# A change to a kernel

A Trainium2 kernel in raw Bass. Each change is traced through the code before it is run; then its result is given, and at the end why.

## The inputs

From the reference program:

~~~python
kernel_name = 'mk_xattn_seq_d4_seqx_r8_1d9a0a'
~~~

The reference program's inputs, by name, type and shape:

~~~text
x: float32 [16, 128, 256]
ctx_2048: float32 [16, 128, 256]
mask_1x1xSxS2_fc1: float32 [1, 1, 128, 128]
mask_Bx1xSxS2_ff1: float32 [16, 1, 128, 128]
L0_xattn_ln1_s: float32 [256]
L0_xattn_ln1_b: float32 [256]
L0_xattn_w_qkv: float32 [256, 768]
L0_xattn_b_qkv: float32 [768]
L0_xattn_w_ao: float32 [256, 256]
L0_xattn_b_ao: float32 [256]
L0_xattn_ln2_s: float32 [256]
L0_xattn_ln2_b: float32 [256]
L0_xattn_w_q: float32 [256, 256]
L0_xattn_b_q: float32 [256]
L0_xattn_w_kv: float32 [256, 512]
L0_xattn_b_kv: float32 [512]
L0_xattn_w_co: float32 [256, 256]
L0_xattn_b_co: float32 [256]
L0_xattn_ln3_s: float32 [256]
L0_xattn_ln3_b: float32 [256]
L0_xattn_w1: float32 [256, 1024]
L0_xattn_b1: float32 [1024]
L0_xattn_w2: float32 [1024, 256]
L0_xattn_b2: float32 [256]
L1_xattn_Wqkv0: float32 [3072, 128]
L1_xattn_Wqkv1: float32 [3072, 128]
L1_xattn_Winj0: float32 [3072, 128]
L1_xattn_Winj1: float32 [3072, 128]
L1_xattn_Wo: float32 [128, 1024]
L1_xattn_bo: float32 [128]
L1_xattn_r_w_bias: float32 [16, 64]
L2_xattn_Wq: float32 [16, 128]
L2_xattn_bq: float32 [16]
L2_xattn_Wk: float32 [16, 128]
L2_xattn_bk: float32 [16]
L2_xattn_Wv: float32 [128, 128]
L2_xattn_bv: float32 [128]
L3_xattn_theta_w: float32 [64, 128]
L3_xattn_theta_b: float32 [64]
L3_xattn_phi_w: float32 [64, 128]
L3_xattn_phi_b: float32 [64]
L3_xattn_g_w: float32 [64, 128]
L3_xattn_g_b: float32 [64]
L3_xattn_w_w: float32 [128, 64]
L3_xattn_w_b: float32 [128]
L3_xattn_bn_gamma: float32 [128]
L3_xattn_bn_beta: float32 [128]
L3_xattn_bn_mean: float32 [128]
L3_xattn_bn_var: float32 [128]
~~~

## The kernel

This version passes the check below. Parts that the changes do not touch are left out, as marked.

~~~python
from contextlib import ExitStack
import numpy as np
import concourse.bass as bass
from concourse import mybir
F32 = mybir.dt.float32
F32R = mybir.dt.float32r
ALU = mybir.AluOpType
ACT = mybir.ActivationFunctionType
AX = mybir.AxisListType
P = 128
B = 16
D = 256
# ... lines 13 to 21 left out
class Event:
    def __init__(self, ctx, nc, name, per, unit=1, credit=1):
        self.sem = ctx.enter_context(nc.semaphore(name))
        self.per, self.unit, self.credit = per * unit, unit, credit
    def at(self, i, k=0):
        return self.sem, (i + 1) * self.per + (k + 1) * self.unit
class Banks:
    def __init__(self, ctx, nc, tag, names, banks):
        n = len(banks)
        assert len(names) % n == 0
        self.place = {name: (k % n, k // n) for k, name in enumerate(names)}
# ... lines 33 to 37 left out
    def free(self, name, i):
        j, k = self.place[name]
        return self.out_ev[j].at(i, k - 1)
    def full(self, name, i):
        j, k = self.place[name]
        return self.full_ev[j].at(i, k)
# ... lines 44 to 46 left out
    def fills(self, name):
        return self.full_ev[self.place[name][0]].sem
    def reads(self, name):
        return self.out_ev[self.place[name][0]].sem
# ... lines 51 to 57 left out
ROWS = {n: k * D for k, n in enumerate(("bv0", "bao", "bcv", "bco", "b2", "bvpg"))}
def program(nc, x, ctx_in, ctxT, smask, cmask, cols_in, rows_in, wqkv_in, wao_in, wq_in, wkv_in, wco_in,
            w1_in, w2_in, wz_in, wi_in, wo_in, wqk2_in, wvpg_in, theta_in, ww_in, out, dbg=None, phases="ABC"):
    with ExitStack() as ctx:
# ... lines 62 to 64 left out
        xs = sb("xs", [P, B, D])
# ... lines 66 to 88 left out
        if dbg is not None:
            s_dbg = ctx.enter_context(nc.semaphore("s_dbg"))
            block = nc.Block()
            with block:
                @block.sync
                def _(sp):
                    sp.dma_start(dbg.rearrange("b p d -> p b d"), xs[:, :, :]).then_inc(s_dbg, 16)
                    sp.wait_ge(s_dbg, 16)
def layer0(nc, v):
    (psum, xs, ident, mean_w, cols, half_neg, col) = (v[n] for n in (
        "psum", "xs", "ident", "mean_w", "cols", "half_neg", "col"))
# ... lines 100 to 102 left out
    NB = 2
# ... lines 104 to 110 left out
    with ExitStack() as ctx:
# ... lines 112 to 116 left out
        def event(name, per, unit=1, credit=1):
            e = Event(ctx, nc, name, per, unit, credit)
# ... lines 119 to 170 left out
        PLACE = {name: (k % 2, k // 2) for k, (name, _) in enumerate(FILLED)}
# ... lines 172 to 176 left out
        def free(name, i):
            bank, k = PLACE[name]
            return lin_out[bank].at(i - OFF[name], k - 1)
        def full(name, i):
            bank, k = PLACE[name]
            return lin_full[bank].at(i - OFF[name], k)
# ... lines 183 to 195 left out
        def start(bank):
            order = [n for n, _ in FILLED if PLACE[n][0] == bank]
            return len(order) + next(g * len(order) + k for g in range(BODIES) for k, n in enumerate(order)
# ... lines 199 to 205 left out
        rstd_done = [event(f"rstd{k}_done", 1) for k in range(3)]
# ... lines 207 to 252 left out
        def of_pair(event, i, p, a, u, per=1):
# ... lines 254 to 260 left out
            return event.at(at[0], at[1] // per)
# ... lines 262 to 268 left out
        def early_inputs(s):
            return (ub[:, :, :] if s else xs[:, 0:NB, :]).rearrange("p b (c l) -> p c b l", c=2)
        block = ctx.enter_context(nc.Block())
        @block.sync
        def _(sp):
            for e in events:
                if e not in lin_full and e not in lin_out:
                    sp.nop().then_inc(e.sem, e.credit * e.per)
            for bank in range(2):
                sp.nop().then_inc(lin_full[bank].sem, start(bank))
                sp.nop().then_inc(lin_out[bank].sem, start(bank))
            def load_x(i):
                sp.dma_start(x_in[:, :, :], v["x"].rearrange("b s d -> s b d")[:, bass.ds(i * NB, NB), :])\
                    .then_inc(input_in.sem, 16)
            def load_ctx(i):
                sp.dma_start(cT[:, :, :], v["ctxT"].rearrange("(c p) t -> p c t", c=2)[:, :, bass.ds(i * TOK, TOK)])\
                    .then_inc(ctxT_in.sem, 16)
            def load_mask(i):
                sp.dma_start(cross_mul[:, :, :], v["cmask"].rearrange("b q k -> q b k")[:, bass.ds(i * NB, NB), :])\
# ... lines 288 to 292 left out
            def next_ctx(i):
                sp.wait_ge(*full("cv", i - 1))
# ... lines 295 to 313 left out
            for n, w in enumerate(raws):
# ... lines 315 to 324 left out
        def _(pool):
# ... lines 326 to 334 left out
            pool.affine_select(out=ident[:, :], in_=ident[:, :], compare_op=ALU.not_equal, fill=1.0, base=0,
                               pattern=[[-1, P]], channel_multiplier=1).then_inc(consts_made, 1)
            pool.affine_select(out=head_rows[:, :], in_=head_rows[:, :], compare_op=ALU.is_ge, fill=0.0, base=0,
                               pattern=[[-HD0, 8]], channel_multiplier=1).then_inc(ident_step, 1)
            pool.wait_ge(ident_step, 3)
            pool.affine_select(out=head_rows[:, :], in_=head_rows[:, :], compare_op=ALU.is_ge, fill=0.0,
# ... lines 341 to 343 left out
            def inverse_std(i, p, k):
# ... lines 345 to 348 left out
                pool.tensor_tensor(rstd[:, k, :], var_eps[:, k, :], half_neg[:, 0:NB], ALU.pow)\
                    .then_inc(rstd_done[k].sem, 1)
# ... lines 351 to 367 left out
            def early_rests():
                for n in (2, 3):
                    for k, (low, raw) in enumerate(zip(early(lows[n]), early(raws[n]))):
                        pool.wait_ge(early_hi, 4 * k + n + 1)
                        pool.tensor_tensor(low, raw, first_hi[:, n, 2 * k:2 * k + 2, :].bitcast(F32), ALU.subtract)
# ... lines 373 to 400 left out
        def _(pe):
            def bank(name, i):
                pe.wait_ge(*free(name, i))
# ... lines 404 to 422 left out
            def tokens_out(i, name, w, at, src, chunks, batches, g):
                ps = bank(name, i)
                for n, b in enumerate(batches):
# ... lines 426 to 439 left out
            def linear(i, g, name):
# ... lines 441 to 450 left out
                elif name == "q":
                    pe.wait_ge(*out("T0", i))
                    features_out(i, name, wqkv, 0, lnT[0], g)
                elif name == "k":
                    features_out(i, name, wqkv, D, lnT[0], g)
                elif name == "v":
                    tokens_out(i, name, wqkv, 2 * D, lnT[0], 2, both, g)
                elif name == "o":
                    tokens_out(i, name, wao, 0, oT[0], 2, both, g)
                elif name == "cq":
                    pe.wait_ge(*out("T1", i))
                    features_out(i, name, wq, 0, lnT[1], g)
                elif name == "ck":
                    pe.wait_ge(*ctxT_in.at(i))
                    features_out(i, name, wkv, 0, cT, g)
                elif name == "cv":
                    tokens_out(i, name, wkv, D, cT, 2, both, g)
                elif name == "co":
                    tokens_out(i, name, wco, 0, oT[1], 2, both, g)
                elif name[0] == "f":
# ... lines 471 to 474 left out
                elif g == R0 - 1:
# ... lines 476 to 578 left out
        def _(act):
            def affine(i, name, dsts, g):
                act.wait_ge(*full(name, i))
# ... lines 582 to 585 left out
            def hidden(i, g, f):
                name = f"f{f}"
                act.wait_ge(*full(name, i))
# ... lines 589 to 599 left out
            def read(i, g, name):
                if name[0] == "T":
                    k = int(name[1])
                    act.wait_ge(*full(("v", "cq", "f3")[k], i - 1))
                    affine(i, name, [(lnT[k][:, m, :], m, col("ln_b", 2 * k + m), col("ln_s", 2 * k + m))
                                     for m in range(2)], g)
                elif name in ("q", "cq"):
# ... lines 607 to 612 left out
                elif name in ("k", "ck"):
# ... lines 614 to 622 left out
            def copy_turned(a, i, u, ri, n):
# ... lines 624 to 627 left out
                nc.scalar.copy(ring_t[:, n % RE, :], turn_bank).then_inc(probsT_done.sem, 1)
            def early_rounding():
                act.wait_ge(l1_weights_in, 64)
                act.wait_ge(first_u_in, 16)
                for k in range(2):
                    for n, raw in enumerate(raws):
                        nc.scalar.copy(first_hi[:, n, 2 * k:2 * k + 2, :], early(raw)[k]).then_inc(early_hi, 1)
                    nc.scalar.copy(zu[0][:, k, :, :, :], early_inputs(k)).then_inc(early_zu_hi, 1)
# ... lines 636 to 691 left out
        def _(dve):
# ... lines 693 to 701 left out
            def normalise(i, p, k, src):
                dve.wait_ge(*rstd_done[k].at(i))
                dve.wait_ge(*full(f"T{k}", i - 1))
# ... lines 705 to 712 left out
            def spread_values(i, g, name, a, bias):
                if g == 0:
                    dve.wait_ge(vm_zeroed, a + 1)
                dve.wait_ge(*full(name, i))
# ... lines 717 to 723 left out
            def add_product(i, g, name, dst, src, k):
                dve.wait_ge(*full(name, i))
# ... lines 726 to 739 left out
            def gated(i, p, f):
                if f == 0:
                    dve.wait_ge(*full("y1", i - 1))
# ... lines 743 to 746 left out
            def output(i, g, b):
                name = f"y{b}"
                dve.wait_ge(*full(name, i))
                if b == 0:
                    dve.wait_ge(*residual_biased[2].at(i))
                read_out(name, nc.vector.scalar_tensor_tensor(
                    out=xs[:, bass.ds(i * NB + b, 1), :].rearrange("p a d -> p (a d)"), in0=lin(name)[:, 0:D],
                    scalar=0.5, in1=x_mlp[:, b, :], op0=ALU.mult, op1=ALU.add), g)
# ... lines 755 to 771 left out
            def divide(a, i, u, ri, n):
                b = u // QUAD
                dve.wait_ge(*pv_done.at(ri, n // QUAD))
                if u == 0:
                    dve.wait_ge(*(full("co", i - 1) if a else full("o", i - 1)))
# ... lines 777 to 816 left out
            def body(j, g):
# ... lines 818 to 831 left out
                pairs(output, -5, 0)
# ... lines 833 to 845 left out
                pairs(output, -5, 1)
# ... lines 847 to 884 left out
class Turns:
    def __init__(self, ctx, nc, tag, order, banks):
        self.place = {key: (k % 2, k // 2) for k, key in enumerate(order)}
# ... lines 888 to 892 left out
    def first(self, key):
        return self.place[key][1] == 0
    def free(self, key, i=0):
        j, k = self.place[key]
        assert k > 0
        return self.out_sem[j], k
    def full(self, key, i=0):
        j, k = self.place[key]
        return self.full_sem[j], k + 1
# ... lines 902 to 904 left out
    def fills(self, key):
        return self.full_sem[self.place[key][0]]
    def reads(self, key):
        return self.out_sem[self.place[key][0]]
# ... lines 909 to 911 left out
def third_stage(nc, v, ctx, late, joins):
    (psum, xs, ident, half_neg, col) = (v[n] for n in ("psum", "xs", "ident", "half_neg", "col"))
# ... lines 914 to 955 left out
    work = Turns(ctx, nc, "l2_work", order, [psum[:, 6 + j, :] for j in range(2)])
# ... lines 957 to 970 left out
    def sync(sp):
# ... lines 972 to 993 left out
        for n in range(HALVES):
            if n % 2 == 0 and n // 2 + 2 < ROUNDS:
                sp.wait_ge(*work.full(("b", n + 1)))
# ... lines 997 to 1030 left out
    def tensor(pe):
        mm = nc.tensor.matmul
        def take(key):
            if work.first(key):
                for w in joins["work_free"]:
                    pe.wait_ge(*w)
            else:
                pe.wait_ge(*work.free(key))
            return work.psum(key)
        def queries_keys(i):
# ... lines 1041 to 1047 left out
            for t in range(2):
                for b in range(G):
                    src = xs[:, i * G + b, :] if t == 0 else cg[i % 2][:, b, :]
                    last = mm(ps[b * QROWS:(b + 1) * QROWS, t * D:(t + 1) * D], wqk[:, t, :], src,
                              start=True, stop=True)
            last.then_inc(work.fills(("qk", i)), 1)
        def values(n, b):
# ... lines 1055 to 1059 left out
            last.then_inc(work.fills(key), 1)
# ... lines 1061 to 1075 left out
        def thetas(n):
# ... lines 1077 to 1080 left out
            last.then_inc(work.fills(("t", n)), 1)
        def gram(n):
# ... lines 1083 to 1089 left out
            last.then_inc(work.fills(("g", n)), 1)
# ... lines 1091 to 1107 left out
        def times_v(n):
# ... lines 1109 to 1112 left out
            elif n < HALVES - 1:
# ... lines 1114 to 1119 left out
        def heads(n):
# ... lines 1121 to 1124 left out
            last.then_inc(work.fills(("h", n)), 1)
# ... lines 1126 to 1152 left out
    def scalar(act):
        def read_queries_keys(i):
            act.wait_ge(*work.full(("qk", i)))
            if i > 0:
                act.wait_ge(scores_done, 4 * i)
            for t, bias in enumerate(("bq2", "bk2")):
                last = nc.scalar.activation(qk[:, t, :], work.psum(("qk", i))[:, t * D:(t + 1) * D], ACT.Identity,
                                            bias=col(bias))
            last.then_inc(work.reads(("qk", i)), 1)
# ... lines 1162 to 1171 left out
        def read_thetas(n):
            act.wait_ge(*work.full(("t", n)))
            if n > 0:
                act.wait_ge(maps_done, n)
            nc.scalar.activation(theta[:, :], work.psum(("t", n))[:, 0:D], ACT.Identity, bias=col("theta_b"))\
                .then_inc(work.reads(("t", n)), 1)
        def read_gram(n):
            act.wait_ge(*work.full(("g", n)))
            if n > 0:
                act.wait_ge(*work.full(("h", n - 1)))
            nc.scalar.activation(gT[:, :], work.psum(("g", n))[:, 0:CI], ACT.Identity, scale=1.0 / D)\
                .then_inc(work.reads(("g", n)), 1)
        def turned_out(n):
# ... lines 1185 to 1187 left out
            nc.scalar.copy(pT[:, 0, :], score_bank[n % 2][0]).then_inc(copied[0], 1)
        def read_heads(n):
            act.wait_ge(*work.full(("h", n)))
            if n > 1:
                act.wait_ge(maps_done, n - 1)
            nc.scalar.copy(hw[:, n % 2, :], work.psum(("h", n))[:, 0:P]).then_inc(work.reads(("h", n)), 1)
# ... lines 1194 to 1214 left out
    def vector(dve):
# ... lines 1216 to 1230 left out
        def read_values(n, b):
# ... lines 1232 to 1234 left out
            dve.wait_ge(*work.full(key))
            nc.vector.tensor_tensor(vpg[:, n % 2, b, :, :], work.psum(key).rearrange("p (j n) -> p j n", j=2),
                                    bvpg[:, :].unsqueeze(1).broadcast_to([P, 2, D]), ALU.add)\
                .then_inc(work.reads(key), 1)
        def add_x(n):
# ... lines 1240 to 1242 left out
            nc.vector.tensor_tensor(x2[:, n % 2, :, :], product(n), xs[:, 2 * n:2 * n + 2, :], ALU.add)\
                .then_inc(x2_made, 1)
        def output(n):
            if n == 0:
                dve.wait_ge(bn_step, 6)
            dve.wait_ge(maps_done, n + 1)
            dve.wait_ge(x2_biased, n + 1)
            if n >= 2:
                dve.wait_ge(out_written[n % 2], 16 * (n // 2))
            nc.vector.scalar_tensor_tensor(out=fin[:, n % 2, :, :], in0=last_map, scalar=bn[:, 2:3],
                                           in1=x2b[:, n % 2, :, :], op0=ALU.mult, op1=ALU.add).then_inc(out_made, 1)
        def step(n):
            more = n + 1 < HALVES
            if not more:
                turned_out(n)
                add_x(n)
                output(n - 1)
# ... lines 1260 to 1266 left out
            if n > 0:
                output(n - 1)
# ... lines 1269 to 1286 left out
def layers123(nc, v):
    (sb_, psum, xs, ident, mean_w, half_neg, col) = (v[n] for n in (
        "sb", "psum", "xs", "ident", "mean_w", "half_neg", "col"))
    (wz0_raw, wz1_raw, wi0_raw, wi1_raw, wzl0, wzl1, wil0, wil1, zu, first_hi) = (v[n] for n in (
        "wz0_raw", "wz1_raw", "wi0_raw", "wi1_raw", "wzl0", "wzl1", "wil0", "wil1", "zu", "first_hi"))
    NB = 2
# ... lines 1293 to 1297 left out
    with ExitStack() as ctx:
# ... lines 1299 to 1303 left out
        def event(name, per, unit=1):
            e = Event(ctx, nc, "l1_" + name, per, unit)
            events.append(e)
            return e
        def place(name, shape):
            with nc.sbuf_tensor(name + "_raw", shape, F32) as raw:
                pass
            return raw, sb(name, shape, F32R)
        late = {}
        def high(name, tenants):
            with ExitStack() as later:
                for n, *shape in tenants:
                    late[n] = later.enter_context(nc.sbuf_tensor(n, [P, *shape], F32))
            return sb(name, [P, 3 * NQ], F32R)
        wo_raw, wol = place("wol", [P, PAIRS, P])
        wz = [[high(f"wzh{c}", LATE_3[c]) for c in range(2)], [wzl0, wzl1]]
        wi = [[high(f"wih{c}", LATE_3[2 + c]) for c in range(2)], [wil0, wil1]]
        wo = [sb("woh", [P, PAIRS, P], F32R), wol]
        q = [sb(f"q{p}", [P, 2, NB, P], F32R) for p in ("h", "l")]
        k = [sb(f"k{p}", [P, 2, NB, P], F32R) for p in ("h", "l")]
        vs = sb("vs", [P, 2, NB, 2, 4 * HD1])
        prob = sb("prob", [P, RE, 2, BANK])
        pT = sb("pT", [P, NB, 2, BANK])
        aT = [sb(f"aT{p}", [P, 2, NB, D], F32R) for p in ("h", "l")]
        ub = v["ub"]
        y, ysq = (sb(f"l1_{n}", [P, NB, D]) for n in ("y", "ysq"))
        neg_max = sb("l1_neg_max", [P, RE, 2, 2])
        z_sum = sb("l1_z_sum", [P, RE, 2, 2])
        z_inv = sb("l1_z_inv", [P, RE, 2, 2])
        var_eps = sb("l1_var_eps", [P, 4])
        rstd = sb("l1_rstd", [P, 4])
        diag = ysq[:, :, :].rearrange("p b (h c) -> p (b h) c", h=2)
        score_bank = [[psum[:, 2 * b + h, :] for h in range(2)] for b in range(NB)]
        pv_bank = psum[:, 4, :]
        wo_bank = psum[:, 5, :]
# ... lines 1339 to 1344 stand in the diff
            if PARTS[n][0] == "v":
                return w[:, 2 * NQ + int(PARTS[n][1]) * D:2 * NQ + (int(PARTS[n][1]) + 1) * D]
            at = int(PARTS[n][2]) * P
            return w[:, 0:2 * NQ].rearrange("p (t c) -> p t c", t=2)[:, :, at:at + P]
        def rounded(name):
            n = "v" + name[1] if name[0] == "v" else "qk" + name[1]
            if n not in PARTS:
                return ()
            k = PARTS.index(n) + 1
            return ((z_lo_made, 2 * k), (i_lo_made, 2 * k)) if k <= AT_ONCE else ((lo_later, 4 * (k - AT_ONCE)),)
        def columns(s, wp, c, name):
            w = (wz, wi)[s][wp][c]
            if name[0] == "v":
                at = 2 * NQ + int(name[1]) * D
                return first_hi[:, 2 * s + c, 2:4, :].rearrange("p t c -> p (t c)") if (wp, name[1]) == (0, "0") \
                    else w[:, at:at + D]
            at = "qk".index(name[0]) * NQ + int(name[1]) * P
            return first_hi[:, 2 * s + c, "qk".index(name[0]), :] if (wp, name[1]) == (0, "0") else w[:, at:at + P]
        wo_hi, wo_lo, wo_in_place = (w[:, :, :].rearrange("p h o -> p (h o)") for w in (*wo, wo_raw))
        wo_in = sem("l1_wo_in")
        hi_made, z_lo_made, i_lo_made, wo_hi_made, wo_lo_made = (sem(n) for n in (
            "weights_hi_made", "z_weights_lo_made", "i_weights_lo_made", "wo_hi_made", "wo_lo_made"))
        z_hi_later, i_hi_later, lo_later = (sem(n) for n in (
            "z_weights_hi_later", "i_weights_hi_later", "weights_lo_later"))
        FILLS = [("q1", "k1", "v0b1"), ("q2", "k2", "v1b0"), ("q3", "k3", "v1b1", "mean"),
                 ("q4", "k4", "v2b0", "var"), ("q5", "k5", "v2b1"), ("q6", "k6", "v3b0", "inv0"),
                 ("q7", "k7", "inv1", "v3b1"), ("q0+", "k0+", "v0b0+")]
        T_Y, T_READ, T_DIAG, T_ZU = 1, 3, 4, 6
        AHEAD = ["q0", "k0", "v0b0"]
        names = AHEAD + [n for fills in FILLS for n in fills if n[-1] != "+"]
        made = [n for n in names if n[0] in "qkv" and n != "var"]
        split = [n for n in made if n[0] in "qk"]
        work = Banks(ctx, nc, "l1_work", names, [psum[:, 6 + j, :] for j in range(2)])
        events += work.full_ev + work.out_ev
        work_hi = event("work_hi", len(split))
        u_in = event("u_in", 1, 16)
        zu_hi = event("zu_hi", 2)
        zu_lo = event("zu_lo", 2)
        scores_done, max_done, exp_done, z_inv_done, probs_done, turned = (event(n, 2 * STEPS) for n in (
            "scores_done", "max_done", "exp_done", "z_inv_done", "probs_done", "turned"))
        copied = [event(f"pT{h}_copied", STEPS) for h in range(2)]
        pv_done = event("pv_done", PAIRS)
        aT_hi = event("aT_hi", PAIRS)
        aT_lo = event("aT_lo", PAIRS)
        wo_done = event("wo_done", PAIRS)
        y_done = event("y_done", 1)
        centred = event("centred", 1)
        squared = event("squared", 1)
        rstd_done = event("rstd_done", 1)
        diagonal = event("diagonal", 1)
        joins = {"work_free": [work.out(n, R1 - 1) for n in names[-2:]], "product_free": y_done.at(R1),
                 "scores_free": tuple(tuple(copied[h].at(R1 - 1, STEPS - NB + b) for h in range(2)) for b in range(NB))}
        work3, HALVES, sync3, gpsimd3, tensor3, scalar3, vector3 = third_stage(nc, v, ctx, late, joins)
        def fills(i, t, last):
            found = []
            for n in FILLS[t]:
                if n[-1] != "+":
                    found.append((n, i))
                elif not last:
                    found.append((n[:-1], i + 1))
            return found
        def is_made(name):
            return name in made
        def tile_of(name):
            if name[0] == "v":
                return vs[:, int(name[1]) % 2, int(name[3]), :, :].rearrange("p c f -> p (c f)")
            return [w[:, :, :, :].rearrange("p c b l -> p (c b l)") for w in (q if name[0] == "q" else k)]
        def behind(i, n, by):
            return (i, n - by) if n >= by else (i - 1, n - by + PAIRS)
        def rounds(eng, body, tail):
            for i in range(R1):
                body(i, first=i == 0, last=i == R1 - 1)
            tail(R1)
# ... lines 1418 to 1425 stand in the diff
            sp.dma_start(wo_raw[:, :, :], v["wo_in"].rearrange("(h r) o -> r h o", r=P)).then_inc(wo_in, 16)
            for i in range(1, R1):
                sp.wait_ge(*zu_lo.at(i - 1, 1))
                load_u(i)
            sync3(sp)
        @block.gpsimd
        def _(pool):
            def norm(i, t, h):
                pool.wait_ge(*z_inv_done.at(i, 2 * t + h))
                e = prob[:, t % RE, h, :].rearrange("p (t c) -> p t c", t=2)
                pool.tensor_tensor(e, e, z_inv[:, t % RE, h, :].unsqueeze(2).broadcast_to([P, 2, D]), ALU.mult)\
                    .then_inc(probs_done.sem, 1)
            scale_and_shift, norms3, bias3 = gpsimd3(pool)
            def inverse_std(i, name, bank=work):
                pool.wait_ge(*bank.out(name, i))
                pool.tensor_tensor(rstd[:, :], var_eps[:, :], half_neg[:, 0:4], ALU.pow).then_inc(rstd_done.sem, 1)
            def rest_part(n):
                for m, (hi, lo, raw) in enumerate(tensors[2:4]):
                    pool.wait_ge(hi_made, len(tensors) * n + m + 3)
                    pool.tensor_tensor(part(lo, n), part(raw, n), part(hi, n).bitcast(F32), ALU.subtract)\
                        .then_inc(i_lo_made, 1)
            def rest_later(n):
                for m, (hi, lo, raw) in enumerate(tensors):
                    pool.wait_ge((z_hi_later, i_hi_later)[m // 2], 2 * (n - AT_ONCE) + m % 2 + 1)
                    pool.tensor_tensor(part(lo, n), part(raw, n), part(hi, n).bitcast(F32), ALU.subtract)\
                        .then_inc(lo_later, 1)
            def body(i, first, last):
                for n in range(PAIRS):
                    for b in range(NB):
                        for h in range(2):
                            norm(i, NB * n + b, h)
# ... lines 1457 to 1463 stand in the diff
                norms3(0)
                for n in range(HALVES):
                    if n + 1 < HALVES:
                        norms3(n + 1)
                    if n == 1:
                        inverse_std(i, ("var",), work3)
                    bias3(n)
            for n in range(AT_ONCE):
                rest_part(n)
            pool.wait_ge(wo_hi_made, 1)
            pool.tensor_tensor(wo_lo, wo_in_place, wo_hi.bitcast(F32), ALU.subtract).then_inc(wo_lo_made, 1)
            rounds(pool, body, tail)
        @block.tensor
        def _(pe):
            mm = nc.tensor.matmul
            def project(i, name):
                ps = work.psum(name)
                if i == 0:
                    for w in rounded(name):
                        pe.wait_ge(*w)
                pe.wait_ge(*work.free(name, i))
                pe.wait_ge(*zu_lo.at(i, 1))
                for c in range(2):
                    o = ps[:, c * D:(c + 1) * D]
                    for s in range(2):
                        for wp, xp in ((0, 0), (0, 1), (1, 0)):
                            flags = {"start": (s, wp, xp) == (0, 0, 0), "stop": (s, wp, xp) == (1, 1, 0)}
                            w = columns(s, wp, c, name)
                            if name[0] in "qk":
# ... lines 1493 to 1495 left out
                last.then_inc(work.fills(name), 1)
# ... lines 1497 to 1536 left out
                            at = (2 * (n % 2) + h) * HD1
                            last = mm(pv_bank[h * HD1:(h + 1) * HD1, b * D:(b + 1) * D],
                                      vs[:, n // 2 % 2, b, kt, at:at + HD1], pT[:, b, h, kt * D:(kt + 1) * D],
                                      start=kt == 0, stop=kt == 1)
                last.then_inc(pv_done.sem, 1)
            def times_wo(i, pair):
                pe.wait_ge(*aT_lo.at(i, pair))
                if pair == 0:
                    pe.wait_ge(*y_done.at(i))
                for wp, ap in ((0, 0), (0, 1), (1, 0)):
                    last = mm(wo_bank, wo[wp][:, pair, :], aT[ap][:, pair % 2, :, :].rearrange("p b d -> p (b d)"),
                              start=(pair, wp, ap) == (0, 0, 0), stop=(pair, wp, ap) == (PAIRS - 1, 1, 0))
                last.then_inc(wo_done.sem, 1)
            queries_keys3, values3, scores3, step3, end3 = tensor3(pe)
            def mean(i, name, bank=work):
                pe.wait_ge(*bank.free(name, i))
                pe.wait_ge(*y_done.at(i))
                mm(bank.psum(name), mean_w[:, :], y[:, :, :].rearrange("p b d -> p (b d)"),
                   start=True, stop=True).then_inc(bank.fills(name), 1)
            def variance(i, name, bank=work):
                pe.wait_ge(*bank.free(name, i))
                pe.wait_ge(*squared.at(i))
                for j in range(4):
                    last = mm(bank.psum(name)[:, j:j + 1], ysq[:, j // 2, j % 2 * P:(j % 2 + 1) * P],
                              mean_w[:, 0:1], start=True, stop=True)
                last.then_inc(bank.fills(name), 1)
            def spread(i, name, b, bank=work):
                pe.wait_ge(*bank.free(name, i))
                pe.wait_ge(*diagonal.at(i))
                for j in range(2):
# ... lines 1567 to 1576 stand in the diff
                        variance(r, name)
                    else:
                        spread(r, name, int(name[3]))
            def body(i, first, last):
                for n in range(PAIRS):
                    f = fills(i, n, last)
                    scores(i, n, 0)
# ... lines 1584 to 1600 stand in the diff
                    values3(0, 1)
            def tail(i):
                times_v(i - 1, PAIRS - 2)
                turn(i - 1, PAIRS - 1, 0)
                turn(i - 1, PAIRS - 1, 1)
                times_wo(i - 1, PAIRS - 2)
                scores3(0)
                values3(1, 0)
                times_v(i - 1, PAIRS - 1)
                values3(1, 1)
                times_wo(i - 1, PAIRS - 1)
                for n in range(HALVES):
                    step3(n)
                    if n == 0:
                        mean(i, ("mean",), work3)
                    if n == 1:
                        variance(i, ("var",), work3)
                    if n == 2:
                        spread(i, ("inv0",), 0, work3)
                        spread(i, ("inv1",), 1, work3)
                end3()
            for name in AHEAD:
                project(0, name)
            rounds(pe, body, tail)
        @block.scalar
        def _(act):
            def exponentials(i, n, b, h):
                t = NB * n + b
                act.wait_ge(*max_done.at(i, 2 * t + h))
# ... lines 1630 to 1633 left out
                                                bias=neg_max[:, t % RE, h, qt:qt + 1],
                                                accum_out=z_sum[:, t % RE, h, qt:qt + 1])
                last.then_inc(exp_done.sem, 1)
            def copy_turned(i, n, b):
                act.wait_ge(*turned.at(i, 2 * (NB * n + b)))
                act.wait_ge(*pv_done.at(i, n - 1))
                nc.scalar.copy(pT[:, b, 0, :], score_bank[b][0]).then_inc(copied[0].sem, 1)
            def round_heads(i, n):
                act.wait_ge(*pv_done.at(i, n))
                act.wait_ge(*wo_done.at(i, n - 2))
                nc.scalar.copy(aT[0][:, n % 2, :, :].rearrange("p b d -> p (b d)"), pv_bank).then_inc(aT_hi.sem, 1)
            def round_work(i, name):
                act.wait_ge(*work.full(name, i))
                if name[0] == "q":
                    nc.scalar.activation(tile_of(name)[0], work.psum(name), ACT.Identity,
                                         bias=col("rwb", int(name[1]))).then_inc(work_hi.sem, 1)
                else:
                    nc.scalar.activation(tile_of(name)[0], work.psum(name), ACT.Identity, scale=SCALE)\
                        .then_inc(work_hi.sem, 1)
            def round_z(i):
                if not isinstance(i, int) or i > 0:
                    act.wait_ge(*work.full("v3b1", i - 1))
                nc.scalar.copy(zu[0][:, 0, :, :, :], xs[:, bass.ds(i * NB, NB), :].rearrange(
                    "p b (c l) -> p c b l", c=2)).then_inc(zu_hi.sem, 1)
            def round_u(i):
                act.wait_ge(*u_in.at(i - 1))
                nc.scalar.copy(zu[0][:, 1, :, :, :], ub[:, :, :].rearrange("p b (c l) -> p c b l", c=2))\
                    .then_inc(zu_hi.sem, 1)
            def round_part(n):
# ... lines 1663 to 1670 stand in the diff
                    exponentials(i, n, 0, 0)
                    exponentials(i, n, 0, 1)
                    if n >= 2 or not first:
                        round_heads(*behind(i, n, 2))
                    if f:
                        round_work(f[0][1], f[0][0])
                    exponentials(i, n, 1, 0)
                    if n >= 1 or not first:
                        copy_turned(*behind(i, n, 1), 0)
                    exponentials(i, n, 1, 1)
                    if f:
                        round_work(f[1][1], f[1][0])
                    if n >= 1 or not first:
                        copy_turned(*behind(i, n, 1), 1)
                    if n == T_ZU and not last:
                        round_z(i + 1)
                        round_u(i + 1)
                    if first:
                        for m in IN_TURN[n]:
                            round_later(m)
            read_queries_keys3, exponentials3, step3, end3 = scalar3(act)
            def tail(i):
                read_queries_keys3(0)
                round_heads(i - 1, PAIRS - 2)
                copy_turned(i - 1, PAIRS - 1, 0)
                copy_turned(i - 1, PAIRS - 1, 1)
                exponentials3(0, 0)
                round_heads(i - 1, PAIRS - 1)
                exponentials3(0, 1)
# ... lines 1700 to 1705 left out
            for n in range(1, AT_ONCE):
                round_part(n)
            act.wait_ge(wo_in, 16)
            nc.scalar.copy(wo_hi, wo_in_place).then_inc(wo_hi_made, 1)
            rounds(act, body, tail)
        @block.vector
        def _(dve):
# ... lines 1713 to 1726 left out
            def rest_heads(i, n):
                dve.wait_ge(*aT_hi.at(i, n))
                hi, lo = (w[:, n % 2, :, :].rearrange("p b d -> p (b d)") for w in aT)
                nc.vector.tensor_tensor(lo, pv_bank, hi.bitcast(F32), ALU.subtract).then_inc(aT_lo.sem, 1)
            def rest_work(i, name):
                if name[0] == "v":
                    dve.wait_ge(*work.full(name, i))
                    nc.vector.tensor_copy(tile_of(name), work.psum(name)).then_inc(work.reads(name), 1)
                    return
                dve.wait_ge(*work_hi.at(i, split.index(name)))
                hi, lo = tile_of(name)
                if name[0] == "q":
                    nc.vector.scalar_tensor_tensor(out=lo, in0=work.psum(name), scalar=col("rwb", int(name[1])),
                                                   in1=hi.bitcast(F32), op0=ALU.add, op1=ALU.subtract)\
                        .then_inc(work.reads(name), 1)
                else:
                    nc.vector.scalar_tensor_tensor(out=lo, in0=work.psum(name), scalar=SCALE, in1=hi.bitcast(F32),
                                                   op0=ALU.mult, op1=ALU.subtract).then_inc(work.reads(name), 1)
            def rest_z(i):
                dve.wait_ge(*zu_hi.at(i, 0))
                z = xs[:, bass.ds(i * NB, NB), :].rearrange("p b (c l) -> p c b l", c=2)
                nc.vector.tensor_tensor(zu[1][:, 0, :, :, :], z, zu[0][:, 0, :, :, :].bitcast(F32), ALU.subtract)\
                    .then_inc(zu_lo.sem, 1)
            def rest_u(i):
                dve.wait_ge(*zu_hi.at(i, 1))
                nc.vector.tensor_tensor(zu[1][:, 1, :, :, :], ub[:, :, :].rearrange("p b (c l) -> p c b l", c=2),
                                        zu[0][:, 1, :, :, :].bitcast(F32), ALU.subtract).then_inc(zu_lo.sem, 1)
            def residual(i):
                dve.wait_ge(*wo_done.at(i - 1, PAIRS - 1))
                for b in range(NB):
                    last = nc.vector.scalar_tensor_tensor(
                        out=y[:, b, :], in0=wo_bank[:, b * D:(b + 1) * D], scalar=col("bo"),
                        in1=xs[:, bass.ds((i - 1) * NB + b, 1), :].rearrange("p a d -> p (a d)"),
                        op0=ALU.add, op1=ALU.add)
                last.then_inc(y_done.sem, 1)
            maxima3, inverse_sums3, read_values3, step3, end3 = vector3(dve)
            def centre(i, name, bank=work):
                dve.wait_ge(*bank.full(name, i))
                yy = y[:, :, :].rearrange("p b d -> p (b d)")
                nc.vector.tensor_tensor(yy, yy, bank.psum(name), ALU.subtract).then_inc(bank.reads(name), 1)
                dve.wait_ge(*bank.out(name, i))
                nc.vector.tensor_tensor(ysq[:, :, :], y[:, :, :], y[:, :, :], ALU.mult).then_inc(squared.sem, 1)
            def read_variance(i, name, bank=work):
                dve.wait_ge(*bank.full(name, i))
                nc.vector.tensor_scalar(var_eps[:, :], bank.psum(name)[:, 0:4], EPS, None, ALU.add)\
                    .then_inc(bank.reads(name), 1)
            def make_diagonal(i):
                dve.wait_ge(*rstd_done.at(i))
                for j in range(4):
# ... lines 1776 to 1785 stand in the diff
                    dve.wait_ge(hi_made, len(tensors) * n + m + 1)
                    nc.vector.tensor_tensor(part(lo, n), part(raw, n), part(hi, n).bitcast(F32), ALU.subtract)\
                        .then_inc(z_lo_made, 1)
            def round_later(n):
                for hi, lo, raw in tensors[2:4]:
                    nc.vector.tensor_copy(part(hi, n), part(raw, n)).then_inc(i_hi_later, 1)
            def rests(found, first):
# ... lines 1793 to 1804 stand in the diff
                    maxima(i, n, 0, 0)
                    maxima(i, n, 0, 1)
                    maxima(i, n, 1, 0)
                    maxima(i, n, 1, 1)
                    inverse_sums(i, n, 0, 0)
                    inverse_sums(i, n, 0, 1)
                    if n >= 2 or not first:
                        rest_heads(*behind(i, n, 2))
                    rests(f[0:1], first)
                    if n >= 1 or not first:
                        copy_turned(*behind(i, n, 1), 0)
                    inverse_sums(i, n, 1, 0)
                    rests(f[1:2], first)
                    inverse_sums(i, n, 1, 1)
                    if n >= 1 or not first:
                        copy_turned(*behind(i, n, 1), 1)
# ... lines 1821 to 1833 stand in the diff
                read_values3(0, 0)
                copy_turned(i - 1, PAIRS - 1, 0)
                read_values3(0, 1)
                copy_turned(i - 1, PAIRS - 1, 1)
                maxima3(0, 0)
                maxima3(0, 1)
                inverse_sums3(0, 0)
                read_values3(1, 0)
                rest_heads(i - 1, PAIRS - 1)
                inverse_sums3(0, 1)
                read_values3(1, 1)
                residual(i)
                for n in range(HALVES):
                    step3(n)
                    if n == 0:
                        centre(i, ("mean",), work3)
                    if n == 1:
                        read_variance(i, ("var",), work3)
                    if n == 2:
                        make_diagonal(i)
                        output(i, ("inv0",), 0, bank=work3)
                        output(i, ("inv1",), 1, bank=work3)
                end3()
            rest_part(0)
            for name in AHEAD[:2]:
                rest_work(0, name)
            for n in range(1, AT_ONCE):
# ... lines 1861 to 1867 stand in the diff
    L0, L1, L2, L3 = ((lambda n, p=p: a[p + n]) for p in ("L0_xattn_", "L1_xattn_", "L2_xattn_", "L3_xattn_"))
    def quarters(x):
        return np.tile(np.concatenate([x, np.zeros_like(x)], axis=-1), 4)
    def padded(w):
        return np.concatenate([w, np.zeros_like(w)], axis=1)
    flat = {"ln_s": [L0("ln1_s"), L0("ln2_s"), L0("ln3_s")], "ln_b": [L0("ln1_b"), L0("ln2_b"), L0("ln3_b")],
            "bq0": [L0("b_qkv")[0:D]], "bk0": [L0("b_qkv")[D:2 * D]], "bcq": [L0("b_q")], "bck": [L0("b_kv")[0:D]],
            "b1": [L0("b1")], "bo": [L1("bo")], "rwb": [L1("r_w_bias").reshape(-1)], "bq2": [quarters(L2("bq"))],
            "bk2": [quarters(L2("bk"))], "theta_b": [L3("theta_b")] * 2, "w_b": [L3("w_b")], "gamma": [L3("bn_gamma")],
            "beta": [L3("bn_beta")], "bn_mean": [L3("bn_mean")], "bn_var": [L3("bn_var")]}
    cols = np.zeros((P, NCOLS), np.float32)
    for name, (at, n) in COLS.items():
        vec = np.concatenate(flat[name])
        if vec.size < P:
            vec = np.concatenate([vec, np.zeros(P - vec.size, np.float32)])
        cols[:, at:at + n] = vec.reshape(n, P).T
    rows = np.concatenate([L0("b_qkv")[2 * D:], L0("b_ao"), L0("b_kv")[D:], L0("b_co"), L0("b2"),
                           L2("bv"), L3("phi_b"), L3("g_b")])
    arrays = {
        "x": a["x"], "ctx_in": a["ctx_2048"], "ctxT": a["ctx_2048"].reshape(B * P, D).T,
        "smask": a["mask_1x1xSxS2_fc1"].reshape(P, P), "cmask": a["mask_Bx1xSxS2_ff1"].reshape(B, P, P),
        "cols_in": cols, "rows_in": rows,
        "wqkv_in": L0("w_qkv"), "wao_in": L0("w_ao"), "wq_in": L0("w_q"), "wkv_in": L0("w_kv"),
        "wco_in": L0("w_co"), "w1_in": L0("w1"), "w2_in": L0("w2"),
        "wz_in": np.concatenate([L1("Wqkv0").T, L1("Wqkv1").T]),
        "wi_in": np.concatenate([L1("Winj0").T, L1("Winj1").T]),
        "wo_in": L1("Wo").T,
        "wqk2_in": np.concatenate([padded(L2("Wq").T), padded(L2("Wk").T)], axis=1),
        "wvpg_in": np.concatenate([L2("Wv").T, L3("phi_w").T, L3("g_w").T], axis=1),
# ... lines 1897 to 1910 left out
~~~

## The check

Each version is built for the chip and then run in the instruction-level simulator with its race detector on. The run must end, and the outputs must be finite and agree with the reference within bounds. A version can fail by a data race, a semaphore race, a deadlock, NaN or inf, wrong values, a read of memory that it has not written, or a refusal by the build. The simulator fills memory that was never written with NaN and refuses most reads of bytes that still belong to an earlier tile. The race detector takes semaphore waits and drains, with what follows from them, as order. Queue order serves between TensorE's matmuls and transposes, except in the row-tile case below; on another engine it does not order a compute instruction's write after an earlier compute instruction's read, whatever the distance. It also counts as data races, when nothing orders them, two engines on one PSUM bank and 32-partition quadrant, reads included; two matmuls from different row tiles of one tiling mode into one bank and quadrant; and two Pool instructions in which different Q7 cores both read or both write the same 16 partitions, the cores being counted from each operand's start partition. A wait on an engine's compute instruction covers its earlier compute instructions. Most reads of SBUF or PSUM bytes last written under another tensor's name are refused, padding included.

## Change 1, to the kernel above

~~~diff
--- before.py
+++ after.py
@@ -1339,6 +1339,7 @@
         PARTS = ["qk1", "qk2", "v1", "qk3", "qk4", "v2", "qk5", "qk6", "v3", "qk7"]
         AT_ONCE = 2
         IN_TURN = [(2, 3), (4,), (5,), (6,), (7, 8), (9,), (), ()]
+        ALL_BY_ACT = 2
         tensors = ((wz[0][0], wz[1][0], wz0_raw), (wz[0][1], wz[1][1], wz1_raw),
                    (wi[0][0], wi[1][0], wi0_raw), (wi[0][1], wi[1][1], wi1_raw))
         def part(w, n):
@@ -1418,8 +1419,9 @@
         block = ctx.enter_context(nc.Block())
         @block.sync
         def _(sp):
+            done = (zu_hi, zu_lo, y_done, squared, rstd_done, diagonal)
             for e in events:
-                sp.nop().then_inc(e.sem, 2 * e.per if e in (zu_hi, zu_lo) else e.per)
+                sp.nop().then_inc(e.sem, 2 * e.per if e in done else e.per)
             def load_u(i):
                 sp.dma_start(ub[:, :, :], v["ctx_in"].rearrange("b p d -> p b d")[:, bass.ds(i * NB, NB), :])\
                     .then_inc(u_in.sem, 16)
@@ -1457,7 +1459,7 @@
                     if first:
                         for m in IN_TURN[n]:
                             rest_later(m)
-                    if n == T_READ:
+                    if n == T_READ and not first:
                         inverse_std(i, "var")
             def tail(i):
                 scale_and_shift()
@@ -1567,10 +1569,13 @@
                     last = mm(bank.psum(name)[:, j * P:(j + 1) * P], mean_w[:, :],
                               diag[:, 2 * b + j, :], start=True, stop=True)
                 last.then_inc(bank.fills(name), 1)
-            def fill(found):
+            def fill(found, first):
                 for name, r in found:
                     if is_made(name):
                         project(r, name)
+                    elif first:
+                        pe.wait_ge(*work.free(name, r))
+                        pe.nop().then_inc(work.fills(name), 1)
                     elif name == "mean":
                         mean(r, name)
                     elif name == "var":
@@ -1584,17 +1589,17 @@
                     scores(i, n, 1)
                     if n >= 2 or not first:
                         times_v(*behind(i, n, 2))
-                    fill(f[0:1])
+                    fill(f[0:1], first)
                     if n >= 1 or not first:
                         turn(*behind(i, n, 1), 0)
-                    fill(f[1:2])
+                    fill(f[1:2], first)
                     if first and n == 2:
                         pe.wait_ge(wo_lo_made, 1)
                     if n >= 2 or not first:
                         times_wo(*behind(i, n, 2))
                     if n >= 1 or not first:
                         turn(*behind(i, n, 1), 1)
-                    fill(f[2:])
+                    fill(f[2:], first)
                 if last:
                     queries_keys3(0)
                     values3(0, 0)
@@ -1663,8 +1668,9 @@
                 for hi, lo, raw in tensors:
                     nc.scalar.copy(part(hi, n), part(raw, n)).then_inc(hi_made, 1)
             def round_later(n):
-                for hi, lo, raw in tensors[0:2]:
-                    nc.scalar.copy(part(hi, n), part(raw, n)).then_inc(z_hi_later, 1)
+                for m, (hi, lo, raw) in enumerate(tensors):
+                    if m < 2 or n == ALL_BY_ACT:
+                        nc.scalar.copy(part(hi, n), part(raw, n)).then_inc((z_hi_later, i_hi_later)[m // 2], 1)
             def body(i, first, last):
                 for n in range(PAIRS):
                     f = fills(i, n, last)
@@ -1776,10 +1782,10 @@
                     last = nc.vector.tensor_scalar(diag[:, j, :], ident[:, :], rstd[:, j:j + 1], float(P),
                                                    ALU.mult, ALU.mult)
                 last.then_inc(diagonal.sem, 1)
-            def output(i, name, b, first=False, bank=work):
+            def output(i, name, b, bank=work):
                 dve.wait_ge(*bank.full(name, i))
                 ps = bank.psum(name)[:, 0:D]
-                to = y[:, b, :] if first else xs[:, bass.ds((i - 1) * NB + b, 1), :].rearrange("p a d -> p (a d)")
+                to = xs[:, bass.ds((i - 1) * NB + b, 1), :].rearrange("p a d -> p (a d)")
                 nc.vector.tensor_tensor(to, y[:, b, :], ps, ALU.mult).then_inc(bank.reads(name), 1)
             def rest_part(n):
                 for m, (hi, lo, raw) in enumerate(tensors[0:2]):
@@ -1793,12 +1799,15 @@
                 for name, r in found:
                     if is_made(name):
                         rest_work(r, name)
+                    elif first:
+                        dve.wait_ge(*work.full(name, r))
+                        dve.nop().then_inc(work.reads(name), 1)
                     elif name == "mean":
                         centre(r, name)
                     elif name == "var":
                         read_variance(r, name)
                     else:
-                        output(r, name, int(name[3]), first)
+                        output(r, name, int(name[3]))
             def body(i, first, last):
                 for n in range(PAIRS):
                     f = fills(i, n, last)
@@ -1821,13 +1830,14 @@
                     rests(f[2:], first)
                     if first:
                         for m in IN_TURN[n]:
-                            round_later(m)
+                            if m != ALL_BY_ACT:
+                                round_later(m)
                     if n == T_Y and not first:
                         residual(i)
                     if n == T_ZU and not last:
                         rest_z(i + 1)
                         rest_u(i + 1)
-                    if n == T_DIAG:
+                    if n == T_DIAG and not first:
                         make_diagonal(i)
             def tail(i):
                 rest_heads(i - 1, PAIRS - 2)
@@ -1861,7 +1871,6 @@
                 rest_part(n)
             for name in AHEAD[2:]:
                 rest_work(0, name)
-            nc.vector.memset(y[:, :, :], 0.0).then_inc(y_done.sem, 1)
             rounds(dve, body, tail)
 def layout(inputs):
     a = {n: np.asarray(x) for n, x in inputs.items()}
~~~

### Trace

1. Hunks in order.
   - `ALL_BY_ACT = 2` is a new constant.
   - SP start credits for `y_done`, `squared`, `rstd_done`, `diagonal` go from 1 to 2.
   - Pool: `inverse_std` is skipped in round 0.
   - PE: `fill` takes `first`. In round 0 the fills mean, var, inv0 and inv1 become a wait plus a nop incrementing the bank's full semaphore.
   - ACT: `round_later(2)` now rounds all four tensors, the last two incrementing `i_hi_later`.
   - DVE: `output` loses `first`. `rests` uses nops for the four fills in round 0. `round_later` skips part 2. `make_diagonal` is skipped in round 0. The memset of `y` is gone.

2. Credits. `Event.at(i)` with per=1 is i+2. Before, `y_done` started at 1 and the memset made it 2; now it starts at 2. `times_wo(0, 0)` waits `y_done.at(0)` = 2, met by the SP nop. `residual(1)` raises it to 3, and `mean(1)` waits 3. At the last, R1, `residual(R1)` gives R1+2, which equals `at(R1)`. Could `residual(1)` increment before SP? It waits `wo_done.at(0, PAIRS-1)`, which follows `times_wo(0, 0)` and so the SP credit. That closes it.

3. `squared`, `rstd_done` and `diagonal`: the round-0 producers `centre(0)`, `inverse_std(0)` and `make_diagonal(0)` are all gone, each replaced by one credit. `variance(1)`, `make_diagonal(1)` and `spread(1)` wait for 3 = 2+1. The counts agree.

4. The bytes of `y`, without the memset. Round-0 readers were `mean`, `centre` and `output(first)`, all skipped now. The first access is the write by `residual(1)`, completed before `mean(1)` through `y_done.at(1)`. `ysq` is first written by `centre(1)`, `var_eps` by `read_variance(1)`, `rstd` by `inverse_std(1)`. No read precedes its write.

5. PE nops. `names` has 3 + (3+3+4+4+3+4+4) = 28 entries, 14 per bank. "mean" is index 12 (bank 0, slot 6), "var" 16 (bank 0), "inv0" 23 (bank 1), "inv1" 26 (bank 0). A nop is a sequencer instruction, and the Trainium skill's PSUM page warns that its increment does not signal completion of earlier engine work. Can it overtake an earlier fill on the same semaphore? `pe.wait_ge(*work.free("mean", 0))` requires the release of index 10 (k3), which DVE gives only after the k3 fill was seen. The earlier full increment has landed, so the overtaking cannot happen. The same holds for k4 (14) before var, k6 (21) before inv0 and q7 (24) before inv1.

6. DVE nops. `dve.wait_ge(*work.full("mean", 0))` is met by the PE nop, which followed the release of k3; so the earlier DVE increment on that out semaphore has landed. The next fill of bank 0, k4, waits for this nop's release, and k3's readers were covered by PE's own earlier wait. The last, inv1, is released at n=6 in `rests(f[2:], first)` after q7 and k7, before v3b1, the same order as PE. No cycle arises.

7. Signatures. The three `fill` calls pass `first`. The tail calls `output(i, ("inv0",), 0, bank=work3)` by keyword, which fits `output(i, name, b, bank=work)`. `name[3]` of "inv0" is "0". Operands of the ACT copy on `tensors[2:4]` are SBUF F32 to F32R, as for its other tensors in `round_part`.

8. Split rounding, `z_hi_later`. ACT alone increments it, two per part, in the order 2, 3, 4, and so on. Pool waits 2*(n-2)+m%2+1: 1, 2 for part 2 and 3, 4 for part 3. One producer in order, matching.

9. Split rounding, `i_hi_later`. Before, DVE was its only producer. Now ACT gives two for part 2 and DVE two each for parts 3 to 9. The total is still 16 over eight parts, so no count is missing and nothing hangs. Pool in `rest_later(2)` waits for values 1 and 2 (m=2, 3) and then reads `part(hi, 2)` of the `wi` tensors, which ACT now writes. In `rest_later(3)` it waits for 3 and 4.

10. Question: must ACT's two increments come before DVE's first two? `IN_TURN[0] = (2, 3)`, so both engines act at the end of n=0 in round 0. ACT, after `exponentials(0, 0, 1, 1)` and `round_work` of k1, runs part 2 (z, z, i, i) and then part 3 (z, z). DVE, after `inverse_sums(0, 0, 1, 1)` and `rests(f[2:], first)` for v0b1, skips 2 and immediately runs part 3, two copies incrementing `i_hi_later`.

11. Waits on DVE before that point: `work_hi` for q1 and k1, `work.full("v0b1", 0)`, and those inside the reductions, some of whose lines are left out. ACT's `exp_done` and `work_hi` increments for n=0 all precede its `round_later(2)`, so even a wait on the last of them covers nothing of part 2. PE's v0b1 fill needs bank 1's release (index 3, q1) and zu, and `rounded("v0b1")` is empty as "v0" is not in `PARTS`. PE cannot carry ACT's later copies either. Nothing orders ACT's part-2 copies before DVE's part-3 copies.

12. Consequence. The Pool wait `i_hi_later` ≥ 1 can be met by ACT's first i copy or by DVE's copy of part 3. Pool's earlier waits on `z_hi_later` (1, 2) cover ACT's z copies only, and ACT's i copies come after those. With DVE ahead, Pool subtracts a `part(hi, 2)` not yet written; with ACT ahead the values are right, but the wait remains ambiguous. The semaphore race is the root, and the data race on `part(hi, 2)` follows from it. Later parts: waits for 3 and above need increments from both engines, since each engine alone gives only two before part 4.

13. Weighing. Nops, credits and the dropped memset close through the bank waits and counts. The open place is `i_hi_later` with two unordered producers, present on every schedule because no wait separates them. The data race on `part(hi, 2)` is its second face. The forecast is a semaphore race at Pool's `rest_later(2)`.

Verdict before the run: it fails with a semaphore race (chance of passing: 6 in 100).

### Result

The version failed with a semaphore race.

~~~text
SemaphoreRace: Pool (I-5727) waits for semaphore $171 i_weights_hi_later >= 1, which can be met by Activation (I-14329) (incremented it to 1) and also by DVE (I-16413) (incremented it to 3), DVE (I-16414) (incremented it to 4): on hardware the wait may pass after either.
~~~

## Trying a fix

Steps 10 to 12 found it: Pool (I-5727) is `rest_later(2)` with m=2, Activation (I-14329) is part 2's first copy, and DVE (I-16413, I-16414) are part 3's. Keeping ACT's increments on `z_hi_later` leaves each semaphore one producer.

~~~diff
--- before.py
+++ after.py
@@ -1449,5 +1449,9 @@
             def rest_later(n):
                 for m, (hi, lo, raw) in enumerate(tensors):
-                    pool.wait_ge((z_hi_later, i_hi_later)[m // 2], 2 * (n - AT_ONCE) + m % 2 + 1)
+                    past = 2 * (n > ALL_BY_ACT)
+                    if m < 2 or n == ALL_BY_ACT:
+                        pool.wait_ge(z_hi_later, 2 * (n - AT_ONCE) + past + m + 1)
+                    else:
+                        pool.wait_ge(i_hi_later, 2 * (n - AT_ONCE) - past + m - 1)
                     pool.tensor_tensor(part(lo, n), part(raw, n), part(hi, n).bitcast(F32), ALU.subtract)\
                         .then_inc(lo_later, 1)
@@ -1671,5 +1675,5 @@
                 for m, (hi, lo, raw) in enumerate(tensors):
                     if m < 2 or n == ALL_BY_ACT:
-                        nc.scalar.copy(part(hi, n), part(raw, n)).then_inc((z_hi_later, i_hi_later)[m // 2], 1)
+                        nc.scalar.copy(part(hi, n), part(raw, n)).then_inc(z_hi_later, 1)
             def body(i, first, last):
                 for n in range(PAIRS):
~~~

ACT alone now raises `z_hi_later`: part 2 takes counts 1 to 4, part 3 takes 5 and 6, and part 9 ends at 18. DVE alone raises `i_hi_later`, from 1 and 2 for part 3 to 14 for part 9. Pool's waits follow these counts, and `lo_later` still gets four per part. No semaphore or space is added. The remaining risk is a second fault behind the first, such as one at the round-0 nops, whose counts appear to close. Chance of passing: 86 in 100.

The patched version passed the check.

The run confirms the per-producer counts; the patched version was not run on a chip. The patch cures the fault, adds no wait, and keeps the whole change, ACT's rounding of part 2 included. No other printed place needs the same repair.

One phrase of the try is wrong: "part 2's first copy". ACT's first two copies of part 2 increment `z_hi_later`; Activation (I-14329) is its third, the first on `i_hi_later`.

## Why change 1 failed

The deciding rule is the race detector's, and the message reports its breach: an increment that a wait did not count, and that could meet the wait in place of a counted one, is safe only if it is ordered after the wait or after the counted increments. DVE's part-3 increments were ordered after neither. Before the change DVE alone incremented `i_hi_later`, part by part.

The result on a chip could be wrong. The Trainium skill (architecture overview) says the engines run in parallel and synchronise only through semaphores, so Pool could subtract a `part(hi, 2)` that ACT has not yet written. That outcome is not run.

The trace in hindsight. The forecast was right, and by the real cause. Steps 10 to 12 decided it, and they hold. Recounted: 28 names; mean, var, inv0 and inv1 at 12, 16, 23 and 26; 2 + 14 = 16 increments. Step 11 touches left-out reduction lines but bounds them by ACT's printed order. The data race on `part(hi, 2)` is likely and was not reported; the patched version passes without one. The credits, the nops and the dropped memset also stand in the patched version.

To carry over. When part of a loop's work moves to another engine, check whether its completion increments still land on a semaphore that the old engine also increments, and, if they do, whether for each wait the increments that it does not count are ordered after the wait or after those that it counts.
